# A change to a kernel

A Trainium2 kernel in Tile. Each change is traced through the code before it is run; then its result is given, and at the end why.

## The inputs

The reference program's inputs, by name, type and shape:

~~~text
x: float32 [1, 64, 64, 96]
L0_conv_in_proj_w: float32 [96, 384]
L0_conv_conv_w: float32 [192, 1, 3, 3]
L0_conv_conv_b: float32 [192]
L0_conv_x_proj_w: float32 [192, 38]
L0_conv_dt_proj_w: float32 [6, 192]
L0_conv_dt_proj_b: float32 [192]
L0_conv_A_log: float32 [192, 16]
L0_conv_D_skip: float32 [192]
L0_conv_out_proj_w: float32 [192, 96]
L0_conv_ln_g: float32 [192]
L0_conv_ln_b: float32 [192]
L1_conv_in_proj_w: float32 [384, 96]
L1_conv_conv_w: float32 [192, 1, 3, 3]
L1_conv_conv_b: float32 [192]
L1_conv_x_proj_weight: float32 [4, 38, 192]
L1_conv_dt_projs_weight: float32 [4, 192, 6]
L1_conv_dt_projs_bias: float32 [4, 192]
L1_conv_A_logs: float32 [4, 192, 16]
L1_conv_Ds: float32 [4, 192]
L1_conv_ln_gamma: float32 [192]
L1_conv_ln_beta: float32 [192]
L1_conv_out_proj_w: float32 [96, 192]
~~~

## The kernel

This version passes the check below. Parts that the changes do not touch are left out, as marked.

~~~python
from contextlib import ExitStack
from functools import partial
import concourse.bass as bass
import concourse.tile as tile
from concourse import mybir
from concourse._compat import with_exitstack
from concourse.masks import make_identity
F32 = mybir.dt.float32
BF16 = mybir.dt.bfloat16
AF = mybir.ActivationFunctionType
ALU = mybir.AluOpType
AX = mybir.AxisListType
PSUM = bass.MemoryType.PSUM
DRAM = bass.MemoryType.DRAM
HW = 64
L = HW * HW
DM = 96
DI = 192
NS = 16
NP = NS // 2
RK = 6
TC = 1024
HT = TC // 2
NCH = L // TC
SR = HT // HW
NEAR = 3 * HW
FEWER = ((64, 1, 2), (32, 2, NP))
GONE = -106.0
NB = 96
NX = 2 * NB + 2 * RK
NC = NB + 2 * RK + NS
V_CW, V_CB, V_G, V_B, V_D = 0, 9, 10, 11, 12
NV = 16
HALF = (slice(0, 64), slice(64, 128))
# ... lines 35 to 47 left out
):
    nc = tc.nc
    const = ctx.enter_context(tc.tile_pool(name="const", bufs=1))
    pers = ctx.enter_context(tc.tile_pool(name="pers", bufs=1))
    wts = ctx.enter_context(tc.tile_pool(name="wts", bufs=1))
# ... lines 53 to 56 left out
    def load_exp_ln():
        table("natural_log_exp_and_others")
    load_exp_ln()
    ident = const.tile([128, 128], F32, name="ident")
    make_identity(nc, ident)
    pos = const.tile([128, 128], F32, name="pos")
    nc.vector.memset(pos, 0.0)
    for half in HALF:
        nc.vector.memset(pos[half, half], 1.0 / DI)
    fold = const.tile([128, 128], F32, name="fold")
    for half in HALF:
        nc.vector.tensor_add(fold[:, half], ident[:, HALF[0]], ident[:, HALF[1]])
    fold2 = const.tile([128, 128], F32, name="fold2")
    nc.vector.tensor_scalar_mul(fold2, fold, 0.5)
    wide = []
    for h in range(2):
        t = const.tile([128, 128], F32, name=f"wide{h}")
        nc.vector.memset(t, 0.0)
        for half in HALF:
            nc.vector.tensor_copy(t[HALF[h], half], ident[HALF[h], HALF[h]])
        wide.append(t)
    one = const.tile([128, 1], F32, name="one")
# ... lines 79 to 101 left out
    u = [pers.tile([128, L // 2], F32, name=f"u{T}") for T in range(3)]
    y = [pers.tile([128, L // 2], F32, name=f"y{T}") for T in range(3)]
    carry = pers.tile([128, 3, NP], F32, name="carry")
    xs = dpool.tile([DM, L], F32, name="xs")
    szd = [dpool.tile([3, 128, L // 2], F32, name=f"szd{l}") for l in range(2)]
    xp = ExitStack()
    xT = xp.enter_context(tc.tile_pool(name="xT0", bufs=1)).tile([DM + 1, L], F32, name="xT0")
# ... lines 109 to 111 left out
    with tc.tile_pool(name="ld", bufs=8) as ld, tc.tile_pool(
        name="ldp", bufs=4, space=PSUM
    ) as ldp:
# ... lines 115 to 118 left out
        for g in range(8):
# ... lines 120 to 122 left out
            nc.scalar.copy(
# ... lines 124 to 128 left out
    def columns(t, h, cols):
        return t.rearrange("p (c r w) -> p w c r", c=NCH, w=HW)[:, cols]
    def of_columns(t, h):
        return t.rearrange("p (w c h r) -> p w c h r", c=NCH, h=2, r=SR)[:, :, :, h, :]
    def along(d, t):
        return t[:, ::-1] if d else t
    def scan_weights(l, p, queue):
        D = 1 + l
        lp = 2 * l + p
        w = swp.tile([128, 2, 3, NC], F32, tag=f"xw{p}", name=f"xw{lp}")
# ... lines 139 to 142 left out
        for d in range(D):
            r = slice(NB + RK * d, NB + RK * d + RK)
            rr = slice(RK * d, RK * d + RK)
            hi = slice(64 * d, 64 * d + 64)
            c0 = NB + 2 * RK + NS * d
            for half in HALF:
                for to, of in ((slice(0, NC - NS), slice(0, NC - NS)), (slice(NC - NS, NC), slice(c0, c0 + NS))):
                    queue.dma_start(
                        out=w[half, d, 0:2, to],
                        in_=xpw[lp, :, d, of].rearrange("(b p) c -> p b c", b=2),
                    )
                    queue.dma_start(out=w[half, d, 2, to], in_=xpw[lp, hi, 2, of])
                queue.dma_start(
                    out=v[r, d, 0:2, half], in_=dtw[lp, rr, d, :].rearrange("r (b p) -> r b p", b=2)
                )
                queue.dma_start(out=v[r, d, 2, half], in_=dtw[lp, rr, 2, hi])
                for b, (of, q) in enumerate(((HALF[0], d), (HALF[1], d), (hi, 2))):
                    queue.dma_start(
                        out=v[NC : NC + 1, d, b, half],
                        in_=alb[lp, of, q, NS : NS + 1].rearrange("p o -> o p"),
                    )
                queue.dma_start(
                    out=e[half, d, 0:2, :],
                    in_=alb[lp, :, d, :].rearrange("(b p) n -> p b n", b=2),
                )
                queue.dma_start(out=e[half, d, 2, :], in_=alb[lp, hi, 2, :])
        return w, v, (a, e, D)
    def layer_weights(l, queue):
        w = {"st": st[l], "next": st[1]}
        w["ipw"] = wts.tile([DM, 2 * DI], F32, name=f"ipw{l}")
        queue.dma_start(out=w["ipw"], in_=ipw[l])
        v = w["v"] = wts.tile([128, 3, NV], F32, name=f"v{l}")
        op = w["op"] = wts.tile([128, 3, DM], F32, name=f"op{l}")
        for half in HALF:
            queue.dma_start(out=v[half], in_=vec[l].rearrange("(b p) n -> p b n", b=3))
        for half in HALF:
            queue.dma_start(out=op[half], in_=opw[l].rearrange("(b p) n -> p b n", b=3))
        w["ds"] = wts.tile([128, 3], F32, name=f"ds{l}")
        nc.vector.reduce_sum(w["ds"], v[:, :, V_D : V_D + 4], axis=AX.X)
        return w
    def decays(am):
        for a, e, D in am:
            for h, half in enumerate(HALF):
                tc.keep_in_program_order(
                    nc.scalar.activation(a[half, 0, 0:D], e[half, 0:D, :, h:NS:2], AF.Exp)
                )
            nc.vector.tensor_scalar_mul(a[:, 1, 0:D], a[:, 0, 0:D], -0.5)
            nc.vector.tensor_scalar_mul(a[:, 0, 0:D], a[:, 0, 0:D], -1.0)
        return [a for a, e, D in am]
    def row_of(rows, m, dst):
        for h, half in enumerate(HALF):
            q = 2 * m + h
            nc.sync.dma_start(
                out=dst[half], in_=rows[q : q + 1, :].to_broadcast(dst[half].shape)
            )
    def both(dst, src, queue=nc.sync):
        for half in HALF:
            for h in range(2):
                queue.dma_start(out=dst[half, ..., h, :], in_=src[HALF[h]])
    class Ordered:
        def __init__(self, engine):
            self.engine = engine
        def __getattr__(self, name):
            op = getattr(self.engine, name)
            return lambda *args, **more: tc.keep_in_program_order(op(*args, **more))
# ... lines 208 to 214 stand in the diff
            once = sc.enter_context(tc.tile_pool(name="near", bufs=1, reuse_waits="tile"))
            nb = sc.enter_context(tc.tile_pool(name="nearb", bufs=2, reuse_waits="tile"))
            pps = sc.enter_context(tc.tile_pool(name="nearp", bufs=1, space=PSUM, reuse_waits="tile"))
            dram = sc.enter_context(tc.tile_pool(name="neard", bufs=1, space=DRAM))
            def parts(t):
                return t.rearrange("p (d w) -> p d w", w=NEAR)
            xd = once.tile([128, WN], F32, name="nxd")
            nc.gpsimd.memset(xd[96:128], 1.0)
            steady = once.tile([128, 2, NEAR], F32, name="steady")
            nc.gpsimd.memset(steady, 1.0)
            nc.gpsimd.memset(steady[:, :, 0:1], 0.0)
            kinds = ((NEAR, 0, 1),) + FEWER
            live = {}
            top = once.tile([128, len(kinds), 3, 4], F32, name="top")
            most = once.tile([128, len(kinds) + 1, 3], F32, name="most")
            flag = once.tile([1, 1], mybir.dt.int32, name="flag")
# ... lines 231 to 238 stand in the diff
                ps = live["mean", c] = live["mean"][:, c % 2]
                for T in range(3):
                    pe.matmul(
                        ps, average[:, T], u[T][:, HT * c : HT * (c + 1)],
                        start=(T == 0), stop=(T == 2),
                    )
            def centre(c):
                s, ps = slice(HT * c, HT * (c + 1)), live.pop(("mean", c))
                for T in range(3):
                    dve.scalar_tensor_tensor(
                        y[T][:, s], u[T][:, s], ds[:, T : T + 1], ps, ALU.mult, ALU.subtract
# ... lines 250 to 284 stand in the diff
            def stored(what, first):
                kept = {}
                for w in (NEAR, kinds[-1][0]):
                    rows = dram.tile([NS, 4 * w], F32, name=f"n{what}{w}")
                    rows = kept[w] = rows.rearrange("n (d w) -> n d w", w=w)
                    sp.dma_start(out=rows, in_=parts(xd[first : first + NS])[:, :, 0:w])
                return kept
            def fetched(what, kept, i):
                n, m0, m1 = kinds[i]
                t = once.tile([128, m1 - m0, 4, n], F32, name=f"n{what}b{n}")
                for h, half in enumerate(HALF):
                    if n in kept:
                        to, of = t[half], kept[n][2 * m0 + h : 2 * m1 : 2]
                    else:
                        to, of = t[half, 0], kept[NEAR][2 * m0 + h, :, 0:n]
                    (sp if what == "B" else pool).dma_start(
                        out=to, in_=of.unsqueeze(0).to_broadcast(to.shape)
                    )
                return t.rearrange("p n d w -> p (n d w)")
            rows = stored("B", 0)
            more = stored("C", NC - NS)
            B = [fetched("B", rows, i) for i in range(len(kinds))]
            cb = [fetched("C", more, i) for i in range(len(kinds))]
            pd = []
            for T in range(3):
                if T == 0:
                    yb = pps.tile([128, 2, 512], F32, tag="y", name="npd0")
                if T == 2:
                    yb = pps.tile([128, 2, 512], F32, tag="m", name="npd2")
                ps = yb[:, T % 2, 0 : 2 * NEAR]
                pd.append(ps)
                for h, half in enumerate(HALF):
                    pe.matmul(
# ... lines 318 to 323 stand in the diff
            w, ln, t, v, sums = (
                once.tile([128, 3, 2 * NEAR], F32, name=f"n{nm}")
                for nm in ("w", "ln", "t", "v", "sums")
            )
            dt, du = (
                once.tile([128, 3, 2, 2 * NEAR], F32, name=f"n{nm}") for nm in ("dt", "du")
            )
            for T in range(3):
                act.activation(w[:, T], pd[T], AF.Abs)
                act.activation(w[:, T], w[:, T], AF.Exp, scale=-1.0)
                act.activation(ln[:, T], w[:, T], AF.Ln, bias=one)
                act.activation(t[:, T], w[:, T], AF.Identity, bias=one)
                dve.scalar_tensor_tensor(v[:, T], pd[T], 0.0, ln[:, T], ALU.max, ALU.add)
                dve.scalar_tensor_tensor(
                    w[:, T], t[:, T], -1.0, w[:, T], ALU.add, ALU.subtract
                )
                dve.tensor_sub(v[:, T], v[:, T], w[:, T])
            tc.keep_in_program_order(nc.scalar.preload_act_table_set("exp_and_others"))
            def across(t, T):
                for h in range(2):
                    sp.dma_start(out=t[HALF[1 - h], T, h, :], in_=t[HALF[h], T, h, :])
            def steps_of(T):
                for h, half in enumerate(HALF):
                    act.copy(dt[half, T, h], v[half, T])
                    dve.tensor_mul(du[half, T, h], v[half, T], us[half, T, h])
                across(dt, T)
                across(du, T)
                dve.tensor_tensor_scan(
                    sums[:, T], steady.rearrange("p d w -> p (d w)"), v[:, T], 0.0,
                    ALU.mult, ALU.add,
                )
            def sums_of(T):
                for h, half in enumerate(HALF):
                    act.copy(S[half, T, h], sums[half, T])
                across(S, T)
            def four(t, T):
                return t[:, T].rearrange("p q (d w) -> p (q d) w", w=NEAR)
            def reach():
                for i, (n, m0, m1) in enumerate(kinds):
                    dve.tensor_mul(
                        top[:, i],
                        S.rearrange("p t q (d w) -> p t (q d) w", w=NEAR)[:, :, :, n - 1],
                        most[:, i, :].unsqueeze(2).to_broadcast([128, 3, 4]),
                    )
                dve.reduce_max(
                    most[:, len(kinds), 0:1], top.rearrange("p i a b -> p (i a b)"), axis=AX.X
                )
                live["most"] = pps.tile([128, 2, 512], F32, tag="j", name="nmost")[0:1, 0, 0:128]
                pe.transpose(live["most"], most[:, len(kinds), 0:1], ident)
            def reached():
                dve.reduce_max(most[0:1, len(kinds), 1:2], live.pop("most"), axis=AX.X)
                dve.tensor_scalar(flag, most[0:1, len(kinds), 1:2], GONE, None, ALU.is_le)
            units = [(T, ks) for T in range(3) for ks in ((0,), (1, 2))]
            units[4:] = units[:3:-1]
            def states(j):
                T, ks = units[j]
                o = 0
                for i in ks:
                    n, m0, m1 = kinds[i]
                    for m in range(m0, m1):
                        yield n, m, slice(o, o + 4 * n)
# ... lines 385 to 425 left out
            def scan(j):
# ... lines 427 to 429 left out
                b = pps.tile([128, 2, 512], F32, tag="m", name=f"nbw{j}")
# ... lines 431 to 434 left out
                for i in ks:
                    n, m0, m1 = kinds[i]
                    s = slice(o, o + 4 * n * (m1 - m0))
                    (dve if j == len(units) - 1 else pool).tensor_mul(hc[:, s], h[:, s], cb[i])
                    o = s.stop
            def add(j):
# ... lines 441 to 443 left out
                if first:
                    live["y"] = pps.tile([128, 2, 512], F32, tag="y", name=f"ny{T}")
                    live["done"] = 0
                blocks = live["y"].rearrange("p a b -> p (a b)")[:, 0 : 4 * NEAR].rearrange(
                    "p (k s w) -> p k s w", k=k, w=HW
                )
                for n, m, s in states(j):
                    w = min(n, HW)
# ... lines 452 to 454 left out
                    cuts = [0] + [c for c in (done // HW, 2) if 0 < c < n // w] + [n // w]
                    for r0, r1 in zip(cuts, cuts[1:]):
                        pe.matmul(
                            blocks[:, r0:r1, :, 0:w], fold2, of[:, r0:r1],
                            start=(r0 * HW >= done), stop=not first and (m in (0, NP - 1)),
# ... lines 460 to 463 left out
            def sum_up(T):
                ps = live.pop(("ps", T)).rearrange("p k s w -> p s k w")
                yT = y[T]
                nears = [
                    (yT[HALF[0], 0:NEAR], ps[HALF[0], 0]),
                    (yT[HALF[1], L // 2 - NEAR :][:, ::-1], ps[HALF[1], 1]),
                ]
                nears = [(to.rearrange("p (k w) -> p k w", w=HW), of) for to, of in nears]
                for h, half in enumerate(HALF):
                    for d, cols in enumerate((slice(0, k), slice(HW - k, HW))):
# ... lines 474 to 477 left out
                        nears.append((columns(yT[half], h, cols), of[:, :, :, h, :]))
                for to, of in nears:
                    dve.tensor_add(to, of, to)
            def near_views(T):
                half0, half1 = HALF
                w = y[T].rearrange("p (q w) -> p q w", w=HW)
                return [
                    (half0, slice(0, NEAR), w[:, 0:k]),
                    (half1, slice(0, NEAR), w[:, L // 2 // HW - k :]),
                    (slice(0, 128), slice(NEAR, NEAR + 32 * k), w[:, :, 0:k]),
                    (slice(0, 128), slice(NEAR + 32 * k, NEAR + 64 * k), w[:, :, HW - k :]),
                ]
            def near_mean(T):
                if T == 0:
                    live["mean"] = pps.tile([128, 2, 512], F32, tag="B", name="nmn")[:, 0]
                    pe.matmul(
                        live["mean"][:, 0 : 2 * NEAR], zeros, steady[0:1].rearrange("p d w -> p (d w)"),
                        start=True, stop=False, skip_group_check=True,
                    )
                for n, (rows, cols, of) in enumerate(near_views(T)):
                    pe.matmul(
                        live["mean"][rows, cols], pos[:, rows], of,
                        start=False, stop=(T == 2), skip_group_check=True,
                    )
            def near_centre(T):
                for n, (rows, cols, to) in enumerate(near_views(T)):
                    of = live["mean"][rows, cols].rearrange("p (q w) -> p q w", w=HW if n < 2 else k)
                    to = to[rows]
                    if n < 2:
                        to, of = to[:, :, k : HW - k], of[:, :, k : HW - k]
                    dve.tensor_sub(to, to, of)
# ... lines 509 to 560 left out
    def far_scans(weights):
        xw, dwb, (am, *_) = (v[0] for v in weights)
        with ExitStack() as sc:
            pre = sc.enter_context(tc.tile_pool(name="fpre", bufs=1))
            mn = sc.enter_context(tc.tile_pool(name="fmn", bufs=2))
            pps = sc.enter_context(tc.tile_pool(name="fps", bufs=1, space=PSUM))
# ... lines 567 to 571 left out
            halves = [slice(0, HT), slice(HT, TC)]
            load_exp_ln()
            def chunk(k, p, d, c):
                first = c == (NCH - 1 if d else 0)
                cols = TC // HW
                us = []
                for T in range(3):
                    ps = pps.tile([128, TC], F32, tag="m", name=f"fu{k}_{T}")
                    for h in range(2):
                        if p == 0:
                            nc.tensor.matmul(
                                ps[:, halves[h]], wide[h], u[T][:, HT * c : HT * (c + 1)],
# ... lines 584 to 586 left out
                        for q, s in enumerate(halves):
                            w0 = cols * c + cols // 2 * q
                            nc.tensor.matmul(
                                of_columns(ps[:, s], h), wide[h],
                                columns(u[T], h, slice(w0, w0 + cols // 2)), start=True, stop=True,
                            )
                    t = pre.tile([128, TC], F32, tag=f"us{T}", name=f"fus{k}_{T}")
                    nc.scalar.copy(t, ps)
                    us.append(t)
                ps = pps.tile([128, TC], F32, tag="m", name=f"fpj{k}")[0:NC]
                for s in halves:
                    for T in range(3):
                        nc.tensor.matmul(
                            ps[:, s], xw[0:64, 0, T, :], us[T][0:64, s],
                            start=(T == 0), stop=(T == 2),
                        )
                nc.scalar.copy(xd[0:NC], ps)
                C = dram.tile([NS, TC], F32, tag="C", name=f"fC{k}")
                nc.sync.dma_start(out=C, in_=xd[NC - NS : NC])
                B3 = pre.tile([NB, TC], BF16, tag="B3", name=f"fB3{k}")
                left = pre.tile([NB, TC], F32, tag="left", name=f"fleft{k}")
                nc.scalar.copy(B3, xd[0:NB])
                for r, of in ((32, xd), (64, xd), (64, left)):
                    q = slice(r, r + 32)
                    nc.gpsimd.tensor_sub(left[q], of[q], B3[q])
                    nc.gpsimd.tensor_copy(B3[q], left[q])
                for T in range(3):
                    ps = pps.tile([128, TC], F32, tag="m", name=f"fpd{k}_{T}")
                    for s in halves:
                        nc.tensor.matmul(
                            ps[:, s], dwb[96 : NC + 1, 0, T, :], xd[96 : NC + 1, s],
# ... lines 618 to 632 left out
                    nc.vector.tensor_mul(du, dt, us[T])
# ... lines 634 to 637 left out
                    nc.scalar.copy(sums[:, T : T + 1], along(d, S)[:, TC - 1 : TC])
                    yp = pps.tile([128, TC], F32, tag="y", name=f"fy{k}_{T}")
                    for m in range(NP):
# ... lines 641 to 645 left out
                        B = pps.tile([128, TC], F32, tag="B", name=f"fB{k}_{T}_{m}")
# ... lines 647 to 658 left out
                        nc.scalar.copy(carry[:, T, m : m + 1], along(d, h)[:, TC - 1 : TC])
# ... lines 660 to 664 left out
                    for h, half in enumerate(HALF):
                        if p == 0:
                            to, of = y[T][half, HT * c : HT * (c + 1)], yp[half, halves[h]]
                        else:
                            to = columns(y[T][half], h, slice(cols * c, cols * (c + 1)))
                            of = of_columns(yp[half], h)
                        nc.vector.tensor_add(to, of, to)
            for k, (p, d, c) in enumerate(GROUPS):
                chunk(k, p, d, c)
    def scans(weights, pps, ready, later):
        xw, dwb, _ = weights
# ... lines 676 to 684 left out
        with ExitStack() as sc:
# ... lines 686 to 691 left out
            halves = [slice(0, HT), slice(HT, TC)]
# ... lines 693 to 704 left out
            def spare(name, tag="v"):
                if tag[0] == "b":
                    return pps.tile([128, TC], F32, tag=tag, name=name)[:, 0:HT]
                return pps.tile([128, HT], F32, tag=tag, name=name)
            def views(t, c):
                k = SR // 2
                v = t.rearrange("p (r two w) -> p r two w", two=2, w=HW)[:, k * c : k * (c + 1)]
                def part(o):
                    return lambda s: s.rearrange("p (r two w) -> p r two w", two=2, w=HW)[:, :, o, :]
# ... lines 714 to 716 left out
            def prelude(k):
# ... lines 718 to 720 left out
                def turn(T):
                    t = pre.tile([128, HT // 2], F32, tag="turn", name=f"turn{k}_{T}")
                    v = views(u[T], c)[1][0]
                    t3 = t.rearrange("p (r w) -> p r w", w=HW)
                    act.copy(t3, v)
                    act.copy(v[:, :, ::-1], t3)
                def project(h):
                    ps = me["pj", h] = spare(f"pj{k}_{h}", tags[h])
                    for T in range(3):
                        pe.matmul(
                            ps[0:NC], xw[p][HALF[h], d, T, :], chunk(u[T], c)[HALF[h]],
                            start=(T == 0), stop=(T == 2),
                        )
                def projected(h):
                    act.copy(xd[0:NC, halves[h]], me["pj", h][0:NC])
                def first_part(h):
                    if h == 0:
                        me["B3"] = pre.tile([NB, TC], BF16, tag="B3", name=f"B3{k}", bufs=3)
                    act.copy(me["B3"][:, halves[h]], me["pj", h][0:NB])
                def less_part(h):
                    pe.matmul(
                        me["pj", h][0:NB], less, me["B3"][:, halves[h]],
                        start=False, stop=True, skip_group_check=True,
                    )
                def next_part(part, h):
                    q = slice(0, 64 - 32 * part)
                    act.copy(me["B3"][q, halves[h]], me["pj", h][q])
                def rows():
                    me["C"] = dram.tile([NS, TC], F32, tag="C", name=f"C{k}")
                    sp.dma_start(out=me["C"], in_=xd[NC - NS : NC])
# ... lines 751 to 757 left out
                def tokens_B_out():
                    t = me["BT"] = pre.tile([128, 8, NS], F32, tag="BT", name=f"BT{k}", bufs=2)
                    act.copy(
# ... lines 761 to 773 left out
                def tokens_du_out(e):
# ... lines 775 to 777 left out
                    act.copy(t, me["tu", e][:, 0:384].rearrange("p (b h c) -> p h b c", h=2, c=64))
                def delta(T):
                    def begin():
                        ps = me["pd", T] = spare(f"pd{k}_{T}", tags[2 + T])
                        for h, half in enumerate(HALF):
                            pe.matmul(
                                ps[half], dwb[p][96 : NC + 1, d, T, half],
                                xd[96 : NC + 1, halves[h]], start=True, stop=True,
# ... lines 786 to 884 left out
            ):
# ... lines 886 to 894 left out
                load_exp_ln()
                am.extend(decays(weights[2]))
# ... lines 897 to 934 left out
            def products(k):
# ... lines 936 to 940 left out
                for i, (slot, counts) in enumerate(turns):
# ... lines 942 to 946 left out
                    for s, count in enumerate(counts):
# ... lines 948 to 953 left out
            def product(k, i, e, h, n):
# ... lines 955 to 960 left out
                act.mul(
# ... lines 962 to 964 left out
            def in_psum(c, ready):
                r = ready["r", c] = pps.tile([128, HT], F32, tag="y0", name=f"r{c}")
                act.copy(r, chunk(u[0], c))
            def early_norms():
                steps = []
                squares = [chunk(u[T], 0) for T in range(3)]
                for c, lead, at, end in ((3, 0, 3, 9), (2, 4, 9, 15), (1, 12, 15, 21)):
                    me, mean = {}, chunk(u[1], c)
                    def average(me, c, of, T, what):
                        if T == 0:
                            me[what] = spare(f"{what}{c}")
                        pe.matmul(me[what], pos, of[T], start=(T == 0), stop=(T == 2))
                    def keep(me, mean):
                        act.copy(mean, me["em"])
# ... lines 979 to 986 left out
                    for T in range(3):
                        steps += [
                            (lead + T, partial(average, me, c, of, T, "em")),
                            (at + 2 * T, partial(centre, T, c, mean)),
                            (at + 2 * T + 1, partial(square, T, c)),
                            (end + T, partial(average, me, c, squares, T, "ev")),
                        ]
                    steps += [(lead + 2.5, partial(keep, me, mean)), (end + 2.5, partial(root, me, c))]
                me, of = {}, [chunk(y[T], 0) for T in range(3)]
                for T, at in enumerate((24, 26, 28)):
                    steps += [(at, partial(average, me, 0, of, T, "em"))]
                steps += [(28, lambda: ready.update(mean=me["em"]))]
                steps += [(23.2, partial(in_psum, 3, ready))]
# ... lines 1000 to 1007 left out
            def fetch_c(k, m):
                cb = state[k]["C", m] = mn.tile([128, TC], F32, tag="cb", name=f"cb{k}_{m}")
                for h, half in enumerate(HALF):
# ... lines 1011 to 1016 left out
            def stage_B(j):
                k, T, m = units[j]
                ps = live["b", j] = pps.tile([128, TC], F32, tag=f"b{j % 2}", name=f"b{j}")
# ... lines 1020 to 1023 left out
            def stage_t(j):
                k, T, m = units[j]
                ps = live["b", j] = pps.tile([128, TC], F32, tag="b1", name=f"b{j}")
# ... lines 1027 to 1053 left out
            def stage_k(j):
                k, T, m = units[j]
                p, d, c = GROUPS[k]
                if c != (NCH - 1 if d == 0 else 0):
                    act.copy(carry[:, T, m : m + 1], along(d, live["h", j])[:, TC - 1 : TC])
# ... lines 1059 to 1062 left out
            def stage_r(j):
# ... lines 1064 to 1066 left out
                if m == 0:
                    ps = live["y", T] = pps.tile([128, HT], F32, tag=f"y{T}", name=f"ys{j}")
                    parts = [(chunk(y[T], c), lambda s: s)] if (p, d) != (1, 0) else views(y[T], c)
                    for q, (view, f) in enumerate(parts):
                        pe.matmul(f(ps), ident, view, start=(q == 0), stop=False)
                ps = live["y", T]
                for h, half in enumerate(HALF):
# ... lines 1074 to 1076 left out
            def stage_y(j):
                k, T, m = units[j]
                p, d, c = GROUPS[k]
                if m == NP - 1:
                    ps = live.pop(("y", T))
                    parts = [(chunk(y[T], c), lambda s: s)] if (p, d) != (1, 1) else views(y[T], c)
                    for view, f in parts:
                        act.copy(view, f(ps))
            steps = [
                (PER * (k - 1) + slot, n, step)
                for k in range(len(GROUPS)) for n, (slot, step) in enumerate(prelude(k))
            ]
            steps += [(at, len(steps) + n, step) for n, (at, step) in enumerate(early_norms())]
# ... lines 1090 to 1112 left out
    def start_y(mul, ds, T, s=slice(0, L // 2)):
        mul(y[T][:, s], u[T][:, s], ds[:, T : T + 1])
    def head(l, xT, w):
        ipw_s, v, ds = w["ipw"], w["v"], w["ds"]
        with ExitStack() as sc:
# ... lines 1118 to 1120 left out
            pad = [cv.tile([128, NCH, SR + 2, HW + 2], F32, name=f"pad{l}_{b}") for b in range(3)]
            for t in pad:
                pool.memset(t[:, :, :, 0:1], 0.0)
                pool.memset(t[:, :, :, HW + 1 : HW + 2], 0.0)
                pool.memset(t[HALF[0], 0, 0, 1 : HW + 1], 0.0)
                pool.memset(t[HALF[1], NCH - 1, SR + 1, 1 : HW + 1], 0.0)
            diag = cv.tile([128, 9, 128], F32, name=f"diag{l}")
            for k in range(9):
                act.mul(diag[:, k, :], ident, v[:, 2, V_CW + k : V_CW + k + 1])
# ... lines 1130 to 1132 left out
            W2 = HW + 2
# ... lines 1134 to 1153 left out
            def project(b, c):
                ps = live["in", b, c] = room(f"in{l}_{b}_{c}", (c + c // 2) % 2)
                for h, half in enumerate(HALF):
# ... lines 1157 to 1161 left out
            def padded(b, c):
                copy = dve.tensor_copy if (b, c) == (1, 2) else act.copy
                copy(
                    pad[b][:, c, 1 : SR + 1, 1 : HW + 1],
                    live.pop(("in", b, c)).rearrange("p (r w) -> p r w", w=HW),
                )
            def borders(b):
                t, n = pad[b], NCH - 1
                row = slice(1, HW + 1)
                h0, h1 = HALF
# ... lines 1172 to 1175 left out
            def gate(b, c):
                ps = live["z", b, c] = room(f"z{l}_{b}_{c}", c % 2)
                for h, half in enumerate(HALF):
# ... lines 1179 to 1191 left out
            def source(b, s, i, j):
                return pad[b][:, s, i : i + SR, j : j + HW]
            def silu(b, cut, of):
                act.activation(
                    u[b][:, cut].rearrange("p (c r w) -> p c r w", r=SR, w=HW), of(), AF.Silu,
                    bias=v[:, b, V_CB : V_CB + 1],
                )
            def whole(of):
                return live.pop(of).rearrange("p (c r w) -> p c r w", c=1, w=HW)
            def tap_pe(b, c, k):
                if k == 0:
                    live["cp", c] = room(f"cp{l}_{b}_{c}", c % 2)
                i, j = taps[k]
                pe.matmul(
                    live["cp", c].rearrange("p (r w) -> p r w", w=HW), diag[:, 3 * i + j, :],
                    source(b, c, i, j), start=(k == 0), stop=(k == 8),
                )
            def tap_dve(b, c, k):
                i, j = taps[k]
                o, n = i * W2 + j, 1 if b == 2 else 2
                if k == 0:
                    live["acc", b, c] = cvp.tile(
                        [128, 3 * HT], F32, tag="acc", name=f"acc{l}_{b}_{c}", bufs=2
                    )[:, 0 : n * SR * W2]
                acc = live["acc", b, c]
                acc = acc.rearrange("p (c t) -> p c t", c=n)[:, :, 0 : SR * W2 - 2]
                of = pad[b].rearrange("p c r w -> p c (r w)")[:, c : c + n, o : o + SR * W2 - 2]
                wk = weight(b, i, j)
                if k == 0:
                    dve.tensor_scalar_mul(acc, of, wk)
                else:
                    dve.scalar_tensor_tensor(acc, of, wk, acc, ALU.mult, ALU.add)
            def tap_act(b, c, k):
                t = cw.tile(
                    [128, HT], F32, tag="tap" if k else "sum", name=f"tap{l}_{b}_{c}_{k}",
                    bufs=3 if k else 2,
                )
                live["tap" if k else "sum", b, c, k] = t
                act.mul(t.rearrange("p (r w) -> p r w", w=HW), source(b, c, *taps[k]), weight(b, *taps[k]))
            def tap_pool(b, c, k):
                acc = live["sum", b, c, 0]
                pool.tensor_add(acc, acc, live.pop(("tap", b, c, k)))
            steps = []
            def at(t, step, *args):
                steps.append((t, len(steps), partial(step, *args)))
            t = 2.5
            for b in (1, 0, 2):
                for c in (2, 3, 1, 0) if b == 1 else (3, 2, 0, 1):
                    at(t, project, b, c)
                    at(t + 1.6, padded, b, c)
                    t += 1.15
                at(t + 0.5, borders, b)
            for c, k0, k1 in ((3, 0, 3), (2, 0, 3), (3, 3, 9), (2, 3, 9)):
                for k in range(k0, k1):
                    at(t, tap_pe, 2, c, k)
# ... lines 1247 to 1252 stand in the diff
                    at(t + 1.3, gated, b, c)
                    t += 1.06
            t = 6.3
            for b, c, k0, k1 in (
                (1, 2, 0, 3), (1, 0, 0, 3), (1, 2, 3, 9), (1, 0, 3, 9), (0, 0, 0, 9), (2, 0, 0, 9)
            ):
                n = 1 if b == 2 else 2
                for k in range(k0, k1):
                    at(t, tap_dve, b, c, k)
                    t += 0.77 if b == 2 else 1.33
                if k1 == 9:
                    at(
                        t + 0.1, silu, b, slice(HT * c, HT * (c + n)),
                        lambda b=b, c=c: live.pop(("acc", b, c)).rearrange(
                            "p (c r w) -> p c r w", r=SR, w=W2
                        )[:, :, :, 0:HW],
                    )
            t = 10.6
            for b, c, k0, k1 in (
                (0, 3, 0, 3), (0, 2, 0, 3), (0, 3, 3, 9), (0, 2, 3, 9), (2, 1, 0, 9)
            ):
                for k in range(k0, k1):
                    at(t - 1.5, tap_act, b, c, k)
                    if k:
                        at(t + 0.01, tap_pool, b, c, k)
                        t += 1.29
                if k1 == 9:
                    at(t + 0.1, silu, b, slice(HT * c, HT * (c + 1)), partial(whole, ("sum", b, c, 0)))
            for _, _, step in sorted(steps, key=lambda at: at[:2]):
                step()
            return [
                partial(start_y, pool.tensor_scalar_mul, ds, b, slice(HT * c, HT * (c + 2)))
                for b, c in ((1, 2), (1, 0), (2, 2), (0, 2), (0, 0), (2, 0))
            ]
    def centre_all():
        with tc.tile_pool(name="fmean", bufs=2, space=PSUM) as ps:
            for c in range(NCH):
                cut = slice(HT * c, HT * (c + 1))
                pm = ps.tile([128, HT], F32, tag="m", name=f"fm{c}")
                for T in range(3):
                    nc.tensor.matmul(pm, pos, y[T][:, cut], start=(T == 0), stop=(T == 2))
                for T in range(3):
                    nc.vector.tensor_sub(y[T][:, cut], y[T][:, cut], pm)
    def tail(l, w, xT):
        op, v = w["op"], w["v"]
        with ExitStack() as sc:
            fin = sc.enter_context(tc.tile_pool(name=f"fin{l}", bufs=3, reuse_waits="tile"))
            fps = sc.enter_context(tc.tile_pool(name=f"fps{l}", bufs=2, space=PSUM, reuse_waits="tile"))
            order = range(NCH - 1, -1, -1)
            sz, live = {}, {}
            for c in order:
# ... lines 1304 to 1308 left out
                cut = slice(TC * c, TC * (c + 1))
                sp.dma_start(out=xT[:, cut], in_=xs[:, cut])
            def at(c):
                return slice(HT * c, HT * (c + 1))
# ... lines 1313 to 1316 left out
            def variance(c):
                pv = live["v", c] = fps.tile([128, HT], F32, tag="v", name=f"v_{l}_{c}")
                for T in range(3):
                    pe.matmul(pv, pos, live.pop(("sq", c, T)), start=(T == 0), stop=(T == 2))
# ... lines 1321 to 1341 left out
            def project(c):
                po = live["o", c] = fps.tile([DM, 2, HT], F32, tag="o", name=f"o{l}_{c}")
                for T in range(3):
                    for h, half in enumerate(HALF):
# ... lines 1346 to 1358 left out
            load_exp_ln()
# ... lines 1360 to 1376 left out
    def last_tail(w, xT, pps, ready):
        op, v = w["op"], w["v"]
        with ExitStack() as sc:
# ... lines 1380 to 1383 left out
            def cut(c):
                return slice(HT * c, HT * (c + 1))
# ... lines 1386 to 1388 left out
            for c in order:
                for T in blocks:
                    sp.dma_start(out=sz[c, T], in_=szd[1][T, :, cut(c)])
                xc = slice(TC * c, TC * (c + 1))
# ... lines 1393 to 1402 left out
            def variance():
                ps = live["var"] = pps.tile([128, HT], F32, tag="v", name="var0")
                for T in blocks:
                    pe.matmul(ps, pos, live["sq", T], start=(T == 0), stop=(T == 2))
            def root(c):
                r = live["r", c] = pps.tile([128, HT], F32, tag="y0", name=f"r{c}")
                if c:
                    act.copy(r, u[0][:, cut(c)])
# ... lines 1411 to 1420 left out
            def scaled(c, T):
                if c == 3:
                    if T != 1:
                        live["q3"] = pps.tile([128, TC], F32, tag="b1", name=f"q{c}{T}")
                    q = live["q3"][:, cut(T % 2)]
                else:
                    q = pps.tile([128, HT], F32, tag=f"y{1 + T % 2}", name=f"q{c}{T}")
# ... lines 1428 to 1445 left out
            def project(c):
                po = pps.tile([128, TC], F32, tag=f"b{1 - c % 2}", name=f"o{c}")[0:DM]
                po = live["o", c] = po.rearrange("p (h t) -> p h t", h=2)
                for T in blocks:
                    for h, half in enumerate(HALF):
# ... lines 1451 to 1458 left out
            def tokens(c):
                for h in range(2):
                    g = 2 * c + h
                    pt = pps.tile([128, HT], F32, tag="y0" if g == 1 else "v", name=f"t{g}")
                    pt = pt[:, 0 : 4 * DM].rearrange("p (j c) -> p j c", j=4)
                    for j in range(4):
                        t = slice(g * HT + 128 * j, g * HT + 128 * (j + 1))
                        pe.transpose(pt[:, j], xT[:, t], ident[0:DM, 0:DM])
                    ob = fin.tile([128, 4, DM], F32, tag="ob", name=f"ob{g}", bufs=4)
                    (dve.tensor_copy if g == 1 else act.copy)(ob, pt)
# ... lines 1469 to 1474 left out
            for T in (0, 1):
                gated(3, T)
            scaled(3, 2)
            root(2)
            gated(3, 2)
            scaled(2, 0)
            gated(2, 0)
            pool_scaled(2, 2)
            affine(2, 2)
            pool_scaled(1, 2)
            pool_gated(2, 2)
            project(3)
            for T in blocks:
                centre(T)
                square(T)
            affine(1, 2)
            scaled(2, 1)
            root(1)
            gated(2, 1)
            pool_scaled(1, 1)
            pool_gated(1, 2)
            variance()
            add(3)
            affine(1, 1)
            pool_gated(1, 1)
            scaled(1, 0)
            root(0)
            gated(1, 0)
            project(2)
            tokens(3)
            pool_scaled(0, 2)
            affine(0, 2)
            pool_gated(0, 2)
            for T in (0, 1):
                scaled(0, T)
            for T in (0, 1):
                gated(0, T)
            project(1)
            add(2)
            tokens(2)
            project(0)
            add(1)
            tokens(1)
            add(0)
            tokens(0)
    ahead = {}
    def look_ahead():
        ahead["w"] = layer_weights(1, sp)
        ahead["sw"] = [scan_weights(1, 1, sp)]
    def look_further():
        ahead["sw"] = [scan_weights(1, 0, sp)] + ahead["sw"]
# ... lines 1526 to 1531 stand in the diff
            sums = ctx.enter_context(
                tc.tile_pool(name="pps", bufs=1, space=PSUM, reuse_waits="tile")
            )
# ... lines 1535 to 1541 stand in the diff
                far_scans(sw)
                centre_all()
        xp = ExitStack()
        xT = xp.enter_context(tc.tile_pool(name=f"xT{l + 1}", bufs=1, reuse_waits="tile")).tile(
            [DM + 1, L], F32, name=f"xT{l + 1}"
        )
        if not l:
            nc.gpsimd.memset(xT[DM : DM + 1], 1.0)
        ones, xT = xT, xT[0:DM]
        last_tail(w, xT, sums, ready) if l else tail(l, w, xT)
    xp.close()
def _packed(inputs):
    import numpy as np
    a = {k: np.asarray(v) for k, v in inputs.items()}
    f = np.float32
    c0, c1 = (lambda n: a["L0_conv_" + n]), (lambda n: a["L1_conv_" + n])
    ipw = np.stack([c0("in_proj_w"), c1("in_proj_w").T])
    opw = np.stack([c0("out_proj_w"), c1("out_proj_w").T])
    vec = np.zeros((2, DI, NV), f)
    for l, (c, g, b) in enumerate(((c0, "ln_g", "ln_b"), (c1, "ln_gamma", "ln_beta"))):
        vec[l, :, V_CW : V_CW + 9] = c("conv_w").reshape(DI, 9)
        vec[l, :, V_CB] = c("conv_b")
        vec[l, :, V_G] = c(g)
        vec[l, :, V_B] = c(b)
    vec[0, :, V_D : V_D + 4] = c0("D_skip")[:, None]
    vec[1, :, V_D : V_D + 4] = c1("Ds").T
    def direction(l, k):
        if l == 0:
            return c0("x_proj_w"), c0("dt_proj_w"), c0("A_log"), c0("dt_proj_b")
        return (
            c1("x_proj_weight")[k].T,
            c1("dt_projs_weight")[k].T,
            c1("A_logs").reshape(4, DI, NS)[k],
            c1("dt_projs_bias")[k],
        )
    xpw = np.zeros((4, 128, 3, NX), f)
    dtw = np.zeros((4, 2 * RK, 3, 128), f)
    alb = np.zeros((4, 128, 3, NS + 1), f)
    lo, hi = slice(0, 128), slice(128, DI)
    for l in range(2):
        for p in range(2):
            for d in range(2):
                xw, dw, al, bi = direction(l, 2 * p + d)
                for T, rows, ch in ((d, lo, lo), (2, slice(64 * d, 64 * d + 64), hi)):
                    o = xpw[2 * l + p, rows, T]
                    for r in range(3):
                        o[:, 32 * r + NS * d : 32 * r + NS * d + NS] = xw[ch, RK : RK + NS]
                        k = NB + 2 * RK + 32 * r + NS * d
                        o[:, k : k + NS] = xw[ch, RK + NS :]
                    o[:, NB + RK * d : NB + RK * d + RK] = xw[ch, :RK]
                    dtw[2 * l + p, RK * d : RK * d + RK, T, rows] = dw[:, ch]
                    alb[2 * l + p, rows, T, :NS] = al[ch]
                    alb[2 * l + p, rows, T, NS] = bi[ch]
    gavg = np.kron(np.eye(32), np.full((3, 3), 1.0 / 3.0)).astype(f)
    return {
        "x": a["x"].reshape(L, DM), "ipw": ipw, "opw": opw, "vec": vec, "xpw": xpw,
        "dtw": dtw, "alb": alb, "gavg": gavg,
    }
def kernel(**inputs):
# ... lines 1601 to 1613 left out
    args.append(nc.dram_tensor("out_0_dram", (L, DM), F32, kind="ExternalOutput").ap())
# ... lines 1615 to 1617 left out
    return r.results[0]["out_0_dram"].reshape(1, HW, HW, DM)
~~~

## The check

Each version is built for the chip and then run in the instruction-level simulator with its race detector on. The run must end, and the outputs must be finite and agree with the reference within bounds. A version can fail by a data race, a semaphore race, a deadlock, NaN or inf, wrong values, a read of memory that it has not written, or a refusal by the build. The simulator fills memory that was never written with NaN and refuses most reads of bytes that still belong to an earlier tile. Tile gives a tile its slot at its first write; tiles of one tag take their slots in the order in which the code first writes them, while other ready work may be reordered; a deadlock over slots is found when the kernel is built.

## Change 1, to the kernel above

~~~diff
--- before.py
+++ after.py
@@ -208,7 +208,7 @@
     pe, act, dve, pool, sp = (
         Ordered(e) for e in (nc.tensor, nc.scalar, nc.vector, nc.gpsimd, nc.sync)
     )
-    def near_scans(weights, ds):
+    def near_scans(weights, ds, xz):
         xw, dwb = (v[0] for v in weights[:2])
         WN = 4 * NEAR
         with ExitStack() as sc:
@@ -231,8 +231,6 @@
             zeros = once.tile([1, 128], F32, name="zeros")
             nc.gpsimd.memset(zeros, 0.0)
             average = once.tile([128, 3, 128], F32, name="average")
-            for T in range(3):
-                act.mul(average[:, T], pos, ds[:, T : T + 1])
             def mean(c):
                 if c % 2:
                     live["mean"] = pps.tile([128, 2, 512], F32, tag="B", name=f"nm{c}")
@@ -250,35 +248,33 @@
                     )
             us = S = once.tile([128, 3, 2, 2 * NEAR], F32, name="nus")
             k = NEAR // HW
+            pj = pps.tile([128, 2, 512], F32, tag="j", name="npj")[0:NC, :, 0 : 2 * NEAR]
+            def outer(h, t):
+                if h:
+                    return t[:, L // 2 - NEAR :][:, ::-1]
+                return t[:, 0:NEAR]
+            def side(t, h, o):
+                if o:
+                    return columns(t, h, slice(HW - k, HW))[:, ::-1, ::-1, ::-1]
+                return columns(t, h, slice(0, k))
+            where = [
+                (pj[:, 0, NEAR * h : NEAR * (h + 1)], h, partial(outer, h)) for h in range(2)
+            ] + [
+                (
+                    of_columns(pj[:, 1, NEAR * o : NEAR * (o + 1)], 1 - h if o else h), h,
+                    partial(lambda t, h, o: side(t, h, o), h=h, o=o),
+                )
+                for o in range(2) for h in range(2)
+            ]
+            for to, h, of in where:
+                for T in (1, 0, 2):
+                    pe.matmul(
+                        to, xz[h][:, T, :], of(u[T]),
+                        start=(T == 1), stop=(T == 2),
+                    )
+            load_exp_ln()
             for T in range(3):
-                ps = pps.tile([128, 2, 512], F32, tag="ymB"[T], name=f"nu{T}")
-                pe.matmul(
-                    ps[:, 0, 0:NEAR], wide[0], u[T][:, 0:NEAR], start=True, stop=True
-                )
-                pe.matmul(
-                    ps[:, 0, NEAR : 2 * NEAR], wide[1], u[T][:, L // 2 - NEAR :][:, ::-1],
-                    start=True, stop=True,
-                )
-                for h in range(2):
-                    pe.matmul(
-                        of_columns(ps[:, 1, 0:NEAR], h), wide[h],
-                        columns(u[T], h, slice(0, k)), start=True, stop=True,
-                    )
-                    pe.matmul(
-                        of_columns(ps[:, 1, NEAR : 2 * NEAR], 1 - h), wide[h],
-                        columns(u[T], h, slice(HW - k, HW))[:, ::-1, ::-1, ::-1],
-                        start=True, stop=True,
-                    )
-                for q, copy in enumerate((act.copy, dve.tensor_copy)):
-                    copy(us[:, T, q], ps[:, q, 0 : 2 * NEAR])
-            pj = pps.tile([128, 2, 512], F32, tag="j", name="npj")[0:NC, :, 0 : 2 * NEAR]
-            for T in range(3):
-                for q in range(2):
-                    pe.matmul(
-                        pj[:, q], xw[HALF[q], 0, T, :], us[HALF[q], T, q],
-                        start=(T == 0), stop=(T == 2),
-                    )
-            load_exp_ln()
+                act.mul(average[:, T], pos, ds[:, T : T + 1])
             xq = xd[0:NC].rearrange("p (q w) -> p q w", q=2)
             act.copy(xq[:, 0], pj[:, 0])
             dve.tensor_copy(xq[:, 1], pj[:, 1])
@@ -318,6 +314,27 @@
                         ps[half], dwb[96 : NC + 1, 0, T, half],
                         xd[96 : NC + 1, 2 * NEAR * h : 2 * NEAR * (h + 1)], start=True, stop=True,
                     )
+            for T in range(3):
+                ps = pps.tile([128, 2, 512], F32, tag="BjB"[T], name=f"nu{T}")
+                pe.matmul(
+                    ps[:, 0, 0:NEAR], wide[0], u[T][:, 0:NEAR], start=True, stop=True
+                )
+                pe.matmul(
+                    ps[:, 0, NEAR : 2 * NEAR], wide[1], u[T][:, L // 2 - NEAR :][:, ::-1],
+                    start=True, stop=True,
+                )
+                for h in range(2):
+                    pe.matmul(
+                        of_columns(ps[:, 1, 0:NEAR], h), wide[h],
+                        columns(u[T], h, slice(0, k)), start=True, stop=True,
+                    )
+                    pe.matmul(
+                        of_columns(ps[:, 1, NEAR : 2 * NEAR], 1 - h), wide[h],
+                        columns(u[T], h, slice(HW - k, HW))[:, ::-1, ::-1, ::-1],
+                        start=True, stop=True,
+                    )
+                for q, copy in enumerate((dve.tensor_copy, dve.tensor_copy)):
+                    copy(us[:, T, q], ps[:, q, 0 : 2 * NEAR])
             am = decays(weights[2])[0]
             for i, (n, m0, m1) in enumerate(kinds):
                 dve.reduce_max(most[:, i, :], am[:, 0, 0, :, m0:m1], axis=AX.X)
@@ -1247,6 +1264,7 @@
                     t += 0.95
                 if k1 == 9:
                     at(t + 0.3, silu, 2, slice(HT * c, HT * (c + 1)), partial(whole, ("cp", c)))
+            t += 0 if l else 5.5
             for b in range(3):
                 for c in range(NCH):
                     at(t, gate, b, c)
@@ -1526,6 +1544,11 @@
     for l in range(2):
         w = ahead.pop("w") if l else layer_weights(0, nc.sync)
         sw = list(zip(*(ahead.pop("sw") if l else [scan_weights(0, 0, nc.sync)])))
+        if not l:
+            xz = [sw[1][0][:, 1, :, 0:NC], sw[0][0][:, 1]]
+            for h, half in enumerate(HALF):
+                nc.gpsimd.memset(xz[h], 0.0)
+                nc.gpsimd.tensor_copy(xz[h][half], sw[0][0][half, 0])
         later = head(l, ones, w)
         xp.close()
         if l:
@@ -1535,7 +1558,7 @@
             ready = {}
             scans(sw, sums, ready, later)
         else:
-            covered = near_scans(sw, w["ds"])
+            covered = near_scans(sw, w["ds"], xz)
             with tc.If(covered < 1):
                 for T in range(3):
                     start_y(nc.scalar.mul, w["ds"], T)
~~~

### Trace

1. Hunks in order.
 - `near_scans` gains `xz`.
 - The three `act.mul(average...)` leave their place after the `zeros` memset.
 - `pj` (tag "j") is now filled straight from `u[T]` through `xz[h]`. The `average` multiplies come after `load_exp_ln()`.
 - The `us` block moves behind the `pd` matmuls, with tags "BjB" instead of "ymB" and both copies on `dve`.
 - In `head`, the gate steps of layer 0 shift by 5.5.
 - In the main loop, `xz` is made from slot 1 of the two weight tiles, with `nc.gpsimd.memset` and `tensor_copy`.
 - The call passes `xz`.

2. What `xz` holds. `scan_weights` returns `w, v, (a, e, D)`, and `zip(*[...])` gives `sw[0] = (w,)`, `sw[1] = (v,)`. So `xz[1]` is `w[:, 1]`, shape [128, 3, 124], since NC = 96+12+16 = 124. `xz[0]` is `v[:, 1, :, 0:124]`. The last axis of `v` takes `half` up to 128, so 0:124 fits. The tile line of `v` is left out. Row NC = 124 is written, so it has at least 125 partitions, but 128 is not printed. With fewer than 128, the K extent would not match `u[T]`; no printed line decides this.

3. Does anything else use slot 1 in layer 0? D = 1 + 0 = 1, so the loop `for d in range(D)` writes only d = 0. The printed readers `dwb[96 : NC + 1, 0, T, half]`, `xw[0:64, 0, T, :]` and `dwb[96 : NC + 1, 0, T, :]` all take index 0. Layer 1 makes new tiles through `scan_weights(1, ...)`. The borrowed slot harms no printed read.

4. Are all bytes of `xz` written before the matmuls? `memset(xz[h], 0.0)` covers the whole view. The copy then fills rows 0..63 of `xz[0]` from `w[0:64, 0]` and rows 64..127 of `xz[1]` from `w[64:128, 0]`, shape [64, 3, 124] on both sides. The source columns 0:108 and 108:124 come from the two DMAs per half for blocks 0:2 and again for block 2, so the source is complete. GpSimd works in SBUF only here, and the Tile dependencies cover DMA to copy, copy after memset, and copy to PE. Closed.

5. Is the mathematics unchanged? Old: `wide[h]` duplicated half h of `u[T]` into both halves of `us`, then `xw[HALF[q], 0, T]` contracted 64 rows. Both halves of `w` hold the same weights (`for half in HALF` with one source), so q picked no different values. New: K = 128, with zeros in the other half. Each term is W_T.T times `u[T][HALF[h]]`, plus zeros times finite `u`. The order 1, 0, 2 changes only rounding.

6. Columns of `pj`, entry by entry.
 - Entry 0: columns 0:192 of bank 0, h = 0, `t[:, 0:NEAR]`. Entry 1: 192:384, h = 1, the last 192 reversed. Both match the old `wide[0]` and `wide[1]` lines.
 - Entries 2 and 3 (o = 0, h = 0, 1): `of_columns(pj[:, 1, 0:192], h)` with `columns(t, h, 0:3)`.
 - Entries 4 and 5 (o = 1): `1 - h if o else h` parses as (1-h) if o, else h. The source is `columns(..., 61:64)` with three reversals, as before.
 Shapes: 192 = 3·4·2·8, so the output is [124, 3, 4, 8] and the source [128, 3, 4, 8], 96 columns. `partial(outer, h)` passes h first and t second; the lambda binds h and o by keyword. Late binding does not bite.

7. PSUM groups. Six groups, each start at T == 1, add T == 0, stop at T == 2. They run one after another on the PE. Does the `start` of entry 3 damage entry 2, whose columns interleave in the same bank? The Trainium skill's PSUM page says `first_mm` clears bits, not data, over the bank and written quadrants. Entry 2 has already ended, so nothing more is added to it. Its data stays.

8. Tags. The visible tags y, m, B, j have one buffer each of two banks, 8 banks in all. The new order of first writes is:
 - `npj` on j;
 - `npd0` on y, `npd2` on m;
 - `nu0` on B, `nu1` on j, `nu2` on B.
 `nu1` needs the readers of `npj` gone: `act.copy(xq[:, 0], ...)` and `dve.tensor_copy(xq[:, 1], ...)`. Both are written earlier and do not depend on any `nu`. `nu2` needs the two `dve` copies of `nu0`, which stand before `nu2` in the code. Later `nmost` takes j after `nu1` is copied. `pd[0..2]` stay in y and m until the Abs and max reads, and no `nu` uses y or m now. With the old "ymB", `nu0` would have waited on y for reads written later; the new string avoids that.

9. Queue cycle? PE order: pj groups, pd matmuls (need `xd`), nu matmuls. DVE: xq copy, then nu copies. ACT: table load, three `average` multiplies, xq copy, then the Exp of `decays`. Each item waits only for items written before it, so no ring forms here.

10. Moved `average`. Its reader `average[:, T]` is inside `def mean(c)`. No printed call of `mean` comes between the definition and the new multiplies, and that stretch is fully printed. `ds` and `pos` are long written. Its users come afterwards, though their calls are in left-out lines.

11. Moved `us`. First readers now: `us[half, T, h]` in `steps_of`, defined after the new place. The old reader in the pj matmuls is gone. `S` is the same tile and is written by `sums_of`. Its `act.copy` comes after the `du` product if `sums_of` is called later, as in the old order; the calls are left out, and they do not move. The `dve.tensor_copy` from PSUM to fp32 SBUF has one PSUM input and is legal. `ps` is rebound, but `pd` keeps its own views.

12. The `head` shift. Gates start 5.5 later in layer 0 and keep their mutual gaps of 1.06 and 1.3. They share `room` with `cp` tiles, whose last silu is at t + 0.3 of an earlier t, so a later gate only finds the room freer. Tap tiles with bufs=3 keep their own spacing of t - 1.5 to t + 0.01. All steps run inside `head`, before `xp.close()`, so `xT` is still live. The body of `gated` and its tile are left out.

13. Weighing. Every read has a writer before it, sums and column maps agree, and the slot order has no ring. The riskiest new access is `xz[h][:, T, :]` against the full `u[T]`. It is closed by `nc.gpsimd.memset(xz[h], 0.0)` followed by the half copies; only the unseen partition count of `v` remains. The forecast is a pass.

Verdict before the run: it passes the check (chance of passing: 86 in 100).

### Result

The version passed the check.

## Why change 1 passed

A near version failed with a data race:

~~~text
PsumBankConflict: PSUM bank conflict (core 0): PE WRITE(npj_604) and the earlier PE WRITE(npj_604) both use PSUM bank 0, partitions 0-31, and nothing orders them: the earlier instruction is PE instruction #104 and engine PE is only synchronized with PE instructions through #101. PSUM collision: two Tensor Engine matmuls from different row tiles (stationary operands at SBUF partitions 0 and 64, tiling mode 64x128) write the same PSUM bank quadrant (partitions 0-123 and 0-123) without ordering. The PE array runs different row tiles of one tiling mode concurrently; on trn2 this is NRT error 1004 (PSUM_COLLISION) at 4 or more fp32 columns per matmul and silently wrong sums at 1-2 columns.
[cut]
~~~

From that version to this one:

~~~diff
--- before.py
+++ after.py
@@ -209,5 +209,5 @@
         Ordered(e) for e in (nc.tensor, nc.scalar, nc.vector, nc.gpsimd, nc.sync)
     )
-    def near_scans(weights, ds):
+    def near_scans(weights, ds, xz):
         xw, dwb = (v[0] for v in weights[:2])
         WN = 4 * NEAR
@@ -270,5 +270,5 @@
                 for T in (1, 0, 2):
                     pe.matmul(
-                        to, xw[HALF[h], 0, T, :], of(u[T])[HALF[h]],
+                        to, xz[h][:, T, :], of(u[T]),
                         start=(T == 1), stop=(T == 2),
                     )
@@ -1545,4 +1545,9 @@
         w = ahead.pop("w") if l else layer_weights(0, nc.sync)
         sw = list(zip(*(ahead.pop("sw") if l else [scan_weights(0, 0, nc.sync)])))
+        if not l:
+            xz = [sw[1][0][:, 1, :, 0:NC], sw[0][0][:, 1]]
+            for h, half in enumerate(HALF):
+                nc.gpsimd.memset(xz[h], 0.0)
+                nc.gpsimd.tensor_copy(xz[h][half], sw[0][0][half, 0])
         later = head(l, ones, w)
         xp.close()
@@ -1554,5 +1559,5 @@
             scans(sw, sums, ready, later)
         else:
-            covered = near_scans(sw, w["ds"])
+            covered = near_scans(sw, w["ds"], xz)
             with tc.If(covered < 1):
                 for T in range(3):
~~~

The place most exposed is the `pj` loop: six accumulation groups write two banks, and the weights for h = 0 and h = 1 sit on different SBUF rows. The near version used `xw[HALF[h], 0, T, :]` with `of(u[T])[HALF[h]]`, so entries 0 and 1 of `where` were 64-row matmuls starting at partitions 0 and 64, both writing `pj[:, 0]`. The message names that pair type: "stationary operands at SBUF partitions 0 and 64, tiling mode 64x128", bank 0. The deciding rule is in the message and also on the Trainium skill's PSUM page: different row tiles of one tiling mode may not write one bank quadrant unordered. Program order on the PE does not provide that order. Disjoint columns do not help either.

The passing version writes `to, xz[h][:, T, :], of(u[T])`. Every stationary operand of this loop starts at partition 0 and spans all 128 rows, so no two different row tiles write `pj`. The result stays right because `nc.gpsimd.memset(xz[h], 0.0)` zeroes the unwanted half before `tensor_copy` fills the wanted one, in slot 1, which layer 0 with D = 1 never loads.

The kernel before the change also used 64-row weights, `xw[HALF[q], 0, T, :]`, but each row tile had its own bank, `pj[:, q]`. That pairing protected it.

On a chip. No chip run of this version is shown, and a pass in the simulator leaves that open.

The trace in hindsight. The forecast was right, but the trace never asked about row tiles, the real hazard. Step 5 recorded "K = 128, with zeros in the other half" and used it only for the arithmetic. Step 7 said the groups "run one after another on the PE", which holds here only because of that full height; it tested bit clearing, not collision. Step 13 picked the right access, `xz[h][:, T, :]`, and closed only its initialisation. Step 2 left the partition count of `v` open; the build and run accepting a 128-row `xz[0]` settle it. Steps 10, 11 and 12 lean partly on left-out callers, `room` and `gated`.

To carry over. When matmuls with fewer than 128 contraction rows are regrouped, list the start partition of each stationary operand against the PSUM bank and quadrant it writes. For two row tiles of one tiling mode in one bank quadrant, ordering, separate banks, or a zero-padded full-height operand is a cure.
